# A change to a kernel

A Trainium2 kernel in raw Bass. Each change is traced through the code before it is run; then its result is given, and at the end why.

## The inputs

From the reference program:

~~~python
kernel_name = 'mk_macaron_d2_jaxref_r4_bed7a2'
~~~

The reference program's inputs, by name, type and shape:

~~~text
L0_attn_x: float32 [1, 4096, 256]
L0_attn_Wq: float32 [256, 256]
L0_attn_Wk: float32 [256, 256]
L0_attn_Wv: float32 [256, 256]
L0_attn_Wo: float32 [256, 256]
L0_attn_fmq_w: float32 [32, 32]
L0_attn_fmq_b: float32 [32]
L0_attn_fmk_w: float32 [32, 32]
L0_attn_fmk_b: float32 [32]
L0_attn_rms_w: float32 [32]
L0_ffn_router_w: float32 [8, 256]
L0_ffn_router_b: float32 [8]
L0_ffn_w_up: float32 [8, 512, 256]
L0_ffn_w_down: float32 [8, 256, 512]
L0_ffn_shared_w_up: float32 [1, 512, 256]
L0_ffn_shared_w_down: float32 [1, 256, 512]
L1_attn_Wqvk: float32 [256, 768]
L1_attn_Wo: float32 [256, 256]
L1_ffn_W_fc: float32 [1024, 256]
L1_ffn_W_proj: float32 [256, 1024]
~~~

## The kernel

This version passes the check below. Parts that the changes do not touch are left out, as marked.

~~~python
from contextlib import ExitStack
import concourse.bass as bass
from concourse import mybir
P = 128
D = 256
DC = D // P
EPS = 1e-5
F32 = mybir.dt.float32
F32R = mybir.dt.float32r
BF16 = mybir.dt.bfloat16
U32 = mybir.dt.uint32
ALU = mybir.AluOpType
# ... lines 13 to 23 left out
    def sb(self, name, shape, dt=F32):
        return self.ctx.enter_context(self.nc.sbuf_tensor(f"{self.stage}_{name}", shape, dt))
    def ps(self, name, shape, dt=F32):
        return self.ctx.enter_context(self.nc.psum_tensor(f"{self.stage}_{name}", shape, dt))
    def sem(self, name):
        self.sems.append(self.nc.alloc_semaphore(name=f"{self.stage}_{name}"))
        return self.sems[-1]
BLOCK = 512
BLOCKS = 23
CONSTANTS = ("ident", "cols", "iota")
def stats_buffers(s, T):
    return dict(
        raw=s.sb("ln_raw", [P, T, 6]), tmp=s.sb("ln_tmp", [P, 4, T]), mean=s.sb("ln_mean", [P, T]),
        var=s.sb("ln_var", [P, T]), std=s.sb("ln_std", [P, T]), rstd=s.sb("ln_rstd", [P, T]),
        raw_done=s.sem("ln_raw_done"), step=s.sem("ln_step"), var_done=s.sem("ln_var_done"),
        std_done=s.sem("ln_std_done"), rstd_done=s.sem("ln_rstd_done"))
def dve_stats(dve, x, T, ln, arrived=None):
    if arrived:
        share = T // len(arrived)
        for t in range(T):
            if t % share == 0:
                dve.wait_ge(arrived[t // share], 16)
            dve.bn_stats(ln["raw"][:, t, :], x[:, t, :]).then_inc(ln["raw_done"], 1)
    else:
        unroll = 8
        with dve.Fori(0, T // unroll) as i:
            for k in range(unroll):
                dve.bn_stats(ln["raw"][:, i * unroll + k, :], x[:, i * unroll + k, :]).then_inc(ln["raw_done"], 1)
    raw, tmp, step = ln["raw"], ln["tmp"], ln["step"]
    mean_sum, mean_diff, dev_sum, diff_sq = (tmp[:, k, :] for k in range(4))
    dve.wait_ge(ln["raw_done"], T)
    dve.tensor_tensor(mean_sum, raw[:, :, 1], raw[:, :, 4], ALU.add).then_inc(step, 1)
# ... lines 56 to 58 left out
    dve.tensor_scalar(ln["mean"][:, :], mean_sum, 0.5, None, ALU.mult).then_inc(step, 1)
    dve.scalar_tensor_tensor(out=diff_sq, in0=mean_diff, scalar=0.25, in1=mean_diff,
                             op0=ALU.mult, op1=ALU.mult).then_inc(step, 1)
    dve.wait_ge(step, 5)
    dve.scalar_tensor_tensor(out=ln["var"][:, :], in0=dev_sum, scalar=1.0 / D, in1=diff_sq,
                             op0=ALU.mult, op1=ALU.add).then_inc(ln["var_done"], 1)
    dve.wait_ge(ln["std_done"], 1)
    dve.reciprocal(ln["rstd"][:, :], ln["std"][:, :]).then_inc(ln["rstd_done"], 1)
    dve.wait_ge(ln["rstd_done"], 1)
def act_std(act, ln, eps_col):
    act.wait_ge(ln["var_done"], 1)
    act.activation(ln["std"][:, :], ln["var"][:, :], ACT.Sqrt, bias=eps_col).then_inc(ln["std_done"], 1)
def dve_normalise(dve, out, x, ln, t):
    return dve.tensor_scalar(out, x[:, t, :], ln["mean"][:, bass.ds(t, 1)], ln["rstd"][:, bass.ds(t, 1)],
                             ALU.subtract, ALU.mult)
def load_x(sp, core, x_dram, x_in, const_dram, const_in):
    T = core["T"]
# ... lines 76 to 82 left out
def stage_route(nc, core, stage, x1, x2, xn, route, router, weights, load=None):
    T, x = core["T"], core["x"]
    RING = 4
    G = T // RING
    E = router["E"]
    with ExitStack() as ctx:
        s = Scope(nc, ctx, stage)
        ln = stats_buffers(s, T)
        tr = [s.ps(f"tr{k}", [P, DC, P]) for k in range(RING)]
        xn_ready, tr_done = s.sem("xn_ready"), s.sem("tr_done")
        x1_done, x2_done = s.sem("x1_done"), s.sem("x2_done")
# ... lines 94 to 107 left out
        before = s.sb("before", [P, P])
# ... lines 109 to 111 left out
        slot = s.sb("slot", [P, 2, T])
# ... lines 113 to 161 left out
        def _(dve):
            dve_stats(dve, x, T, ln, x_in)
            if load:
                dve.wait_ge(const_in, 16 * len(CONSTANTS))
            for t in range(RING):
                dve_normalise(dve, xn[:, t, :], x, ln, t).then_inc(xn_ready, 1)
# ... lines 168 to 171 left out
            for t in range(T):
                dve.wait_ge(x1_done, t + 1)
                dve.tensor_tensor(x2[:, :, t * P:(t + 1) * P], tr[t % RING][:, :, :],
                                  x1[:, :, t * P:(t + 1) * P].bitcast(F32), ALU.subtract).then_inc(x2_done, 1)
                if t + RING < T:
                    dve_normalise(dve, xn[:, t + RING, :], x, ln, t + RING).then_inc(xn_ready, 1)
# ... lines 178 to 201 left out
            dve.tensor_scalar(route["share"][:, 0, :], half[:, :], 0.5, None, ALU.mult).then_inc(wstep, 1)
            dve.wait_ge(wstep, 4)
            dve.tensor_tensor(route["share"][:, 1, :], ex[:, :], route["share"][:, 0, :], ALU.mult).then_inc(wstep, 1)
# ... lines 205 to 207 left out
            n, shift = 1, 1
            while shift < T:
                a, b = run[(n - 1) % 2], run[n % 2]
                dve.wait_ge(sstep, n)
                dve.tensor_tensor(b[:, T:2 * T, :], a[:, T:2 * T, :], a[:, T - shift:2 * T - shift, :], ALU.add).then_inc(sstep, 1)
                n, shift = n + 1, shift * 2
# ... lines 214 to 216 left out
            dve.tensor_scalar(fills[:, :], iota[:, 0:E], float(BLOCK), None, ALU.mult).then_inc(sstep, 1)
# ... lines 218 to 225 left out
            for k, shift in enumerate((1, 2, 4)):
                a, b = ends[k % 2], ends[(k + 1) % 2]
                dve.wait_ge(sstep, n)
                dve.tensor_tensor(b[:, E:2 * E], a[:, E:2 * E], a[:, E - shift:2 * E - shift], ALU.add).then_inc(sstep, 1)
                n += 1
            dve.wait_ge(sstep, n)
            dve.tensor_scalar(base[:, :], ends[1][:, E - 1:2 * E - 1], float(BLOCK), None, ALU.mult).then_inc(sstep, 1)
# ... lines 233 to 239 left out
            for k in range(2):
                dve.tensor_tensor(pick[:, k, :, :], pick[:, k, :, :], at_slot[:, :, :], ALU.mult).then_inc(sstep, 1)
# ... lines 242 to 247 left out
            dve.tensor_copy(route["slot"][:, :, :], slot[:, :, :]).then_inc(sstep, 1)
        @block.scalar
        def _(act):
            if load:
                act.wait_ge(const_in, 16 * len(CONSTANTS))
            act_std(act, ln, core["cols"][:, 0:1])
# ... lines 254 to 257 left out
            for t in range(T):
                act.wait_ge(tr_done, t + 1)
# ... lines 260 to 266 left out
        def _(pe):
            def transposes(t):
                pe.wait_ge(xn_ready, t + 1)
                for c in range(DC):
                    mm = pe.transpose(tr[t % RING][:, c, :], xn[:, t, c * P:(c + 1) * P], core["ident"][:, :])
                mm.then_inc(tr_done, 1)
# ... lines 273 to 288 left out
            for t in range(T):
                pe.wait_ge(x2_done, t + 1)
# ... lines 291 to 306 left out
def stage_experts(nc, core, stage, x1, x2, xn, route, first_up, first_dn, up_dram, dn_dram, NE, gather):
    T, x = core["T"], core["x"]
    F = up_dram.shape[2] // DC
    FT = F // P
    TT = BLOCK // P
    G = T // TT
    N = BLOCK
    slots_x, slots_y = route["slots_x"], route["slots_y"]
    with ExitStack() as ctx:
        s = Scope(nc, ctx, stage)
        (raw_up, _, up1, up2), (raw_dn, _, dn1, dn2) = first_up, first_dn
        h = s.sb("h", [P, FT, N])
        h1, h2 = s.sb("h1", [P, FT, N], F32R), s.sb("h2", [P, FT, N], F32R)
# ... lines 320 to 322 left out
        y_out = [xn[:, k * TT:(k + 1) * TT, :] for k in range(2)]
        RING = 8
        y_in = [xn[:, 2 * TT + 2 * k:2 * TT + 2 * k + 2, :] for k in range(RING)]
        hp = [s.ps(f"hp{f}", [P, N]) for f in range(FT)]
# ... lines 327 to 330 left out
        y_got = [s.sem(f"y_got{k}") for k in range(RING)]
        up1_done, up_split, dn1_done, dn_split = (s.sem(n) for n in ("up1_done", "up_split", "dn1_done", "dn_split"))
        hp_ready, act_done, h_split, yp_ready = (s.sem(n) for n in ("hp_ready", "act_done", "h_split", "yp_ready"))
        y_taken, tr_done, xb1_done, xb2_done = (s.sem(n) for n in ("y_taken", "tr_done", "xb1_done", "xb2_done"))
        half_added, added = s.sem("half_added"), s.sem("added")
        block = ctx.enter_context(nc.Block())
        @block.sync
        def _(sp):
            sp.wait_ge(scattered, 16 * 2 * T)
            def store(j):
                sp.wait_ge(y_taken, (G + j) * 2 + 2)
                out = slots_y[j * N:(j + 1) * N, :].rearrange("(t p) d -> p t d", p=P)
                sp.dma_start(out, y_out[j % 2]).then_inc(stored[j % 2], 16)
            for j in range(BLOCKS):
                e = sp.value_load(route["expert"][0:1, j:j + 1], min_val=0, max_val=NE - 2)
                if j >= 2:
                    sp.wait_ge(tr_done, j - 1)
# ... lines 348 to 351 left out
                sp.dma_start(raw_up[:, :], up_dram[bass.ds(e, 1), :, :].rearrange("e p n -> (e p) n")).then_inc(up_in, 16)
# ... lines 353 to 356 left out
                sp.dma_start(raw_dn[:, :], dn_dram[bass.ds(e, 1), :, :].rearrange("e p n -> (e p) n")).then_inc(dn_in, 16)
            store(BLOCKS - 2)
            store(BLOCKS - 1)
            if not gather:
# ... lines 361 to 363 left out
        def _(pool):
            for t in range(T):
                for k in range(2):
                    at = bass.IndirectOffsetOnAxis(ap=route["slot"][:, k, t:t + 1], axis=0)
                    pool.indirect_dma_start(slots_x[:, :], at, xn[:, t, :], None).then_inc(scattered, 16)
            for j in range(BLOCKS):
                n = G + j
                pool.wait_ge(up_in, 16 * (j + 1))
                pool.wait_ge(hp_ready, n * FT)
# ... lines 373 to 380 left out
            if gather:
                for k in range(2):
                    pool.wait_ge(stored[k], 16 * ((BLOCKS + 1 - k) // 2))
            for t in range(T if gather else 0):
                if t >= RING:
                    pool.wait_ge(added, t - RING + 1)
                for k in range(2):
                    at = bass.IndirectOffsetOnAxis(ap=route["slot"][:, k, t:t + 1], axis=0)
                    pool.indirect_dma_start(y_in[t % RING][:, k, :], None, slots_y[:, :], at).then_inc(y_got[t % RING], 16)
        @block.tensor
        def _(pe):
            def ups(n, parts, first):
                for f in range(FT):
                    if not first:
                        pe.wait_ge(act_done, n * FT + f + 1 - FT)
                    k = 0
                    for w, v in parts:
                        for c in range(DC):
                            mm = pe.matmul(hp[f][:, :], w[:, c * F + f * P:c * F + (f + 1) * P], v[c],
# ... lines 400 to 402 left out
            def down(t, f):
                for k, (a, b) in enumerate(((h1, dn1), (h1, dn2), (h2, dn1))):
                    mm = pe.matmul(yp[t // 2][:, t % 2, :], a[:, f, t * P:(t + 1) * P], b[:, f * D:(f + 1) * D],
                                   start=(f == 0 and k == 0), stop=(f == FT - 1 and k == 2))
                return mm
            def downs(n, first):
                for f in range(FT - 1):
                    pe.wait_ge(h_split, n * FT + f + 1)
# ... lines 411 to 414 left out
                pe.wait_ge(h_split, n * FT + FT)
                for u in range(2):
                    down(2 * u, FT - 1)
                for u in range(2):
                    for f in range(FT):
                        mm = down(2 * u + 1, f)
                    mm.then_inc(yp_ready, 1)
            def transposes(j, k):
# ... lines 423 to 428 left out
                mm.then_inc(tr_done, 1)
# ... lines 430 to 446 left out
        def _(act):
            def silus(n, first):
                for f in range(FT):
                    act.wait_ge(hp_ready, n * FT + f + 1)
                    if not first:
                        act.wait_ge(h_split, n * FT + f + 1 - FT)
                    act.activation(h[:, f, :], hp[f][:, :], ACT.Silu)
                    act.activation(h1[:, f, :], hp[f][:, :], ACT.Silu).then_inc(act_done, 1)
            def turned_out(j, k):
                act.wait_ge(tr_done, j + 1)
# ... lines 457 to 472 left out
        def _(dve):
            def splits(n):
                for f in range(FT):
                    dve.wait_ge(act_done, n * FT + f + 1)
# ... lines 477 to 482 left out
            for g in range(G):
                splits(g)
                for u in range(2):
                    dve.wait_ge(yp_ready, g * 2 + u + 1)
                    for i in range(2):
                        tile = x[:, g * TT + 2 * u + i, :]
                        mm = dve.scalar_tensor_tensor(out=tile, in0=yp[u][:, i, :], scalar=0.5, in1=tile,
                                                      op0=ALU.mult, op1=ALU.add)
# ... lines 491 to 496 left out
            for t in range(T if gather else 0):
                y = y_in[t % RING]
                dve.wait_ge(y_got[t % RING], 32 * (t // RING + 1))
                dve.scalar_tensor_tensor(out=y[:, 0, :], in0=y[:, 0, :], scalar=route["share"][:, 0, t:t + 1], in1=x[:, t, :],
                                         op0=ALU.mult, op1=ALU.add).then_inc(half_added, 1)
                dve.wait_ge(half_added, t + 1)
                dve.scalar_tensor_tensor(out=x[:, t, :], in0=y[:, 1, :], scalar=route["share"][:, 1, t:t + 1], in1=y[:, 0, :],
                                         op0=ALU.mult, op1=ALU.add).then_inc(added, 1)
def stage_spikes(nc, core, stage, x1, x2, fc, pj, out_dram=None, late=None):
    T, x = core["T"], core["x"]
    STEPS, BETA, THRESHOLD = 5, 0.9, 1.0
    F = fc[0].shape[1] // DC
    FT = F // P
    HT, UT = 4, 3
    TT = 4
    N = TT * P
    groups = [(t, TT) for t in range(0, T - TT, TT)] + [(T - TT, TT // 2), (T - TT // 2, TT // 2)]
    G = len(groups)
    L = 2 + 3 * (STEPS - 1)
    Y_READ = L - 3
    RING = 8
    EARLY = (3, 4, 6, 7)
# ... lines 519 to 530 stand in the diff
        h1, h2 = s.sb("h1", [P, HT, N], F32R), s.sb("h2", [P, HT, N], F32R)
        y, mem, leak, spk = (s.sb(n, [P, TT, D]) for n in ("y", "mem", "leak", "spk"))
        hp = [s.ps(f"hp{f}", [P, N]) for f in range(UT)]
        trp = s.ps("trp", [P, N])
        yp = [s.ps(f"yp{k}", [P, TT, D]) for k in range(2)]
        weights_in = [s.sem(f"weights_in{n}") for n in range(4)]
        cast_done, split_done = s.sem("cast_done"), s.sem("split_done")
        xn_ready, tr_done, x1_done, x2_done = (s.sem(n) for n in ("xn_ready", "tr_done", "x1_done", "x2_done"))
        hp_ready, relu_done, act_done, h_split = (s.sem(n) for n in ("hp_ready", "relu_done", "act_done", "h_split"))
        h_used, y_ready, neuron, stored = s.sem("h_used"), s.sem("y_ready"), s.sem("neuron"), s.sem("stored")
        block = ctx.enter_context(nc.Block())
        halves = []
        for half in range(2):
            for (w_raw, src, first, second), c in ((fc, DC), (pj, 1)):
# ... lines 545 to 551 stand in the diff
            k = f - (2 if g == 0 else 1)
            return groups[g + 1][0] + k if g + 1 < G and 0 <= k < groups[g + 1][1] else None
        @block.sync
        def _(sp):
            for n, (w_raw, src, _, _) in enumerate(halves):
                sp.dma_start(w_raw, src).then_inc(weights_in[n], 16)
            if out_dram is not None:
                ov = out_dram.rearrange("(t p) d -> p t d", p=P)
                for g, (at, tiles) in enumerate(groups):
                    sp.wait_ge(neuron, g * L + L)
                    sp.dma_start(ov[:, at:at + tiles, :], x[:, at:at + tiles, :]).then_inc(stored, 16)
                sp.wait_ge(stored, 16 * G)
        @block.tensor
        def _(pe):
# ... lines 566 to 572 stand in the diff
            def up(g, f):
                n = g * FT + f
                tile, tiles = groups[g]
                cols = slice(tile % (2 * TT) * P, (tile % (2 * TT) + tiles) * P)
                if f == 0:
                    pe.wait_ge(x2_done, tile + tiles)
                if g == 0 and f % HT == 0:
# ... lines 580 to 583 left out
                for w, v in ((fc[2], x1), (fc[2], x2), (fc[3], x1)):
                    if k == 4 and g == 0 and f % HT == 0:
                        pe.wait_ge(split_done, 2 * (f // HT) + 1)
                    for c in range(DC):
                        at = c * F + f * P
                        mm = pe.matmul(hp[n % UT][:, 0:tiles * P], w[:, at:at + P], v[:, c, cols], start=(k == 0), stop=(k == 5))
                        k += 1
                mm.then_inc(hp_ready, 1)
            def down(g, f):
                n = g * FT + f
# ... lines 594 to 598 left out
                for t in range(groups[g][1]):
                    for k, (a, b) in enumerate(((h1, pj[2]), (h1, pj[3]), (h2, pj[2]))):
                        mm = pe.matmul(yp[g % 2][:, t, :], a[:, f % HT, t * P:(t + 1) * P], b[:, f * D:(f + 1) * D],
                                       start=(f == 0 and k == 0 and t % 2 == 0), stop=(f == FT - 1 and k == 2),
# ... lines 603 to 608 left out
            for g in range(G):
                for f in range(FT):
# ... lines 611 to 613 left out
                    elif 2 <= f < FT - 2:
                        up(g, f + 2)
                    elif f >= FT - 2 and g + 1 < G:
                        up(g + 1, f - FT + 2)
                    if next_tile(g, f) is not None:
                        transposes(next_tile(g, f))
                    down(g, f)
        @block.scalar
        def _(act):
            def cast(n):
                act.wait_ge(weights_in[n], 16)
                w_raw, _, first, _ = halves[n]
                act.activation(first, w_raw, ACT.Copy).then_inc(cast_done, 1)
# ... lines 627 to 632 stand in the diff
                act.wait_ge(hp_ready, n + 1)
                if n >= 2:
                    act.wait_ge(act_done, n - 1)
                act.activation(r[:, n % 2, 0:cols], hp[n % UT][:, 0:cols], ACT.Relu).then_inc(relu_done, 1)
                act.wait_ge(relu_done, n + 1)
                if n >= HT:
                    act.wait_ge(h_split, n + 1 - HT)
                act.activation(h[:, n % HT, 0:cols], r[:, n % 2, 0:cols], ACT.Square)
                if n >= HT:
                    act.wait_ge(h_used, n + 1 - HT)
                act.activation(h1[:, n % HT, 0:cols], r[:, n % 2, 0:cols], ACT.Square).then_inc(act_done, 1)
            def copy_y(g):
                act.wait_ge(h_used, (g + 1) * FT)
                if g:
                    act.wait_ge(neuron, (g - 1) * L + 3)
                tiles = groups[g][1]
# ... lines 649 to 658 stand in the diff
                for f in range(FT):
                    if f == 0:
                        if g:
                            copy_y(g - 1)
                        squares(g, 2)
                        squares(g, 3)
                    elif 2 <= f < FT - 2:
                        squares(g, f + 2)
                    elif f >= FT - 2 and g + 1 < G:
# ... lines 668 to 691 stand in the diff
                if n >= HT:
                    pool.wait_ge(h_used, n + 1 - HT)
                cols = groups[g][1] * P
                pool.tensor_tensor(h2[:, n % HT, 0:cols], h[:, n % HT, 0:cols], h1[:, n % HT, 0:cols].bitcast(F32),
# ... lines 696 to 715 stand in the diff
                if late:
                    share, y_row = late[2], y_in[t % RING]
                    dve.wait_ge(y_got[t % RING], 32 * (t // RING + 1))
                    dve.scalar_tensor_tensor(out=y_row[:, 0, :], in0=y_row[:, 0, :], scalar=share[:, 0, t:t + 1], in1=x[:, t, :],
                                             op0=ALU.mult, op1=ALU.add).then_inc(half_added, 1)
                    dve.wait_ge(half_added, t + 1)
                    dve.scalar_tensor_tensor(out=x[:, t, :], in0=y_row[:, 1, :], scalar=share[:, 1, t:t + 1], in1=y_row[:, 0, :],
                                             op0=ALU.mult, op1=ALU.add).then_inc(added, 1)
                    dve.wait_ge(added, t + 1)
                dve.bn_stats(raw[:, t, :], x[:, t, :]).then_inc(raw_done, 1)
            def part_var(q):
                at = slice(q * TT, (q + 1) * TT)
                mean_sum, mean_diff, dev_sum, diff_sq = (tmp[:, n, at] for n in range(4))
                dve.wait_ge(raw_done, (q + 1) * TT)
                dve.tensor_tensor(mean_sum, raw[:, at, 1], raw[:, at, 4], ALU.add).then_inc(ln_step, 1)
# ... lines 731 to 737 stand in the diff
                dve.wait_ge(ln_step, 6 * q + 6)
                dve.tensor_tensor(var[:, at], dev_sum, diff_sq, ALU.add).then_inc(var_done, 1)
            def split(n):
                dve.wait_ge(cast_done, n + 1)
                w_raw, _, first, second = halves[n]
                dve.tensor_tensor(second, w_raw, first.bitcast(F32), ALU.subtract).then_inc(split_done, 1)
            def rest(t):
                dve.wait_ge(x1_done, t + 1)
# ... lines 746 to 755 stand in the diff
                dve.wait_ge(y_ready, g + 1)
                return dve.tensor_scalar(rows(spk, g), rows(y, g), THRESHOLD, None, ALU.is_gt)
            def decay(k):
                return lambda g: dve.scalar_tensor_tensor(out=rows(leak, g), in0=rows(mem if k > 1 else y, g), scalar=BETA,
                                                          in1=rows(yp[g % 2], g), op0=ALU.mult, op1=ALU.add)
            def reset(k):
                return lambda g: dve.scalar_tensor_tensor(out=rows(mem, g), in0=rows(mem if k > 1 else y, g),
# ... lines 763 to 767 left out
            def add_to_x(g):
                at, tiles = groups[g]
                xg = x[:, at:at + tiles, :]
                return dve.scalar_tensor_tensor(out=xg, in0=rows(spk, g), scalar=0.5 / STEPS, in1=xg,
                                                op0=ALU.mult, op1=ALU.add)
# ... lines 773 to 778 left out
                    dve.wait_ge(neuron, g * L + k)
                chain[k](g).then_inc(neuron, 1)
            def neuron_steps(g, lo, hi):
                for k in range(lo, hi):
                    neuron_step(g, k)
            def part(q):
                for t in range(q * TT, (q + 1) * TT):
# ... lines 786 to 808 stand in the diff
                for k in range(TT):
                    neuron_steps(g - 1, done, EARLY[k])
# ... lines 811 to 817 stand in the diff
                    part_var(g + 3)
                neuron_steps(g - 1, done, L)
            neuron_steps(G - 1, 0, L)
def wait_if(eng, sem, value):
    if not isinstance(value, int) or value > 0:
        eng.wait_ge(sem, value)
def stage_linear_attention(nc, core, stage, ins, slots_y, slot, share):
    T, x = core["T"], core["x"]
    H, DV, DF = 8, 32, 64
    NP = H // 2
    SCALE = DF ** -0.5
    with ExitStack() as ctx:
        s = Scope(nc, ctx, stage)
        RING, PART, AHEAD = 8, 4, 6
        y_in = [s.sb(f"y_in{k}", [P, 2, D]) for k in range(RING)]
        raw, tmp = s.sb("ln_raw", [P, T, 6]), s.sb("ln_tmp", [P, 4, T])
        ln = dict(mean=s.sb("ln_mean", [P, T]), rstd=s.sb("ln_rstd", [P, T]))
        var = s.sb("ln_var", [P, T])
        y_got = [s.sem(f"y_got{k}") for k in range(RING)]
        half_added, added, raw_done, ln_step, var_done, rstd_done = (s.sem(n) for n in (
            "half_added", "added", "raw_done", "ln_step", "var_done", "rstd_done"))
# ... lines 839 to 845 left out
        xn, xT = s.sb("xn", [P, 2, D]), s.sb("xT", [P, 2, DC, P])
# ... lines 847 to 849 left out
        S = s.sb("S", [P, NP, 2 * DV])
        o, sq, on, oT = s.sb("o", [P, 2, D]), s.sb("sq", [P, 2, D]), s.sb("on", [P, 2, D]), s.sb("oT", [P, DC, P])
        ss, ms, rs = s.sb("ss", [P, 2, H]), s.sb("ms", [P, 2, H]), s.sb("rs", [P, 2, H])
        half_neg = s.sb("half_neg", [P, H])
        bank0, bank4 = s.ps("bank0", [P, 512]), s.ps("bank4", [P, 512])
        trp, vp = bank0[:, 0:D].rearrange("p (c q) -> p c q", c=DC), bank0[:, D:2 * D]
# ... lines 856 to 861 left out
        w_in, fm_in, zeroed, prep, half_set = (s.sem(n) for n in ("w_in", "fm_in", "zeroed", "prep", "half_set"))
        wf_ready, wf_done = s.sem("wf_ready"), s.sem("wf_done")
        names = ("xn_ready", "tr_done", "xT_done", "q_ready", "k_ready", "v_ready", "q_done", "k_done", "v_done",
# ... lines 865 to 889 left out
        def _(pool):
            pool.memset(half_neg[:, :], -0.5).then_inc(half_set, 1)
            pool.wait_ge(half_set, 1)
            def gather(t):
                if t >= RING:
                    pool.wait_ge(added, t - RING + 1)
                for k in range(2):
                    at = bass.IndirectOffsetOnAxis(ap=slot[:, k, t:t + 1], axis=0)
                    pool.indirect_dma_start(y_in[t % RING][:, k, :], None, slots_y[:, :], at).then_inc(y_got[t % RING], 16)
            def part_rstd(q):
                at = slice(q * PART, (q + 1) * PART)
                pool.wait_ge(var_done, q + 1)
                pool.tensor_tensor(ln["rstd"][:, at], var[:, at], half_neg[:, 0:PART], ALU.pow).then_inc(rstd_done, 1)
            for t in range(RING):
                gather(t)
            part_rstd(0)
            for t in range(T):
                if t + RING < T:
                    gather(t + RING)
                pool.wait_ge(m["ms_done"], t + 1)
                wait_if(pool, m["on_done"], t - 1)
                pool.tensor_tensor(rs[:, t % 2, :], ms[:, t % 2, :], half_neg[:, :], ALU.pow).then_inc(m["rs_done"], 1)
# ... lines 912 to 914 left out
        def _(pe):
# ... lines 916 to 924 left out
            def x_transposes(t, k):
                pe.wait_ge(m["xn_ready"], t + 1)
                wait_if(pe, m["v_done"], t)
                for c in range(DC):
                    mm = pe.transpose(trp[:, c, :], xn[:, k, c * P:(c + 1) * P], core["ident"][:, :])
                mm.then_inc(m["tr_done"], 1)
# ... lines 931 to 1011 left out
        def _(act):
            for n, src in enumerate((qp, kp)):
# ... lines 1014 to 1016 left out
                act.activation(w_feat[n][:, :, :, 1, :], src[:, :, :].rearrange("p (c j) (h e) -> p c (j h) e", c=DC, e=32),
                               ACT.Copy, scale=-1.0).then_inc(wf_done, 1)
            act.wait_ge(prep, 3)
            def front(t, k):
                act.wait_ge(m["tr_done"], t + 1)
                wait_if(act, m["v_ready"], t - 1)
                act.activation(xT[:, k, :, :], trp, ACT.Copy).then_inc(m["xT_done"], 1)
                wait_if(act, m["o_ready"], t - 1)
                act.wait_ge(m["q_ready"], t + 1)
                act.activation(qf[:, k, :, :], qp[:, :, :], ACT.Exp, bias=b_col[0][:, 0:1]).then_inc(m["q_done"], 1)
                act.wait_ge(m["k_ready"], t + 1)
                act.activation(kf[:, k, :, :], kp[:, :, :], ACT.Exp, bias=b_col[1][:, 0:1]).then_inc(m["k_done"], 1)
# ... lines 1029 to 1031 left out
            def o_out(t, k):
                act.wait_ge(m["o_ready"], t + 1)
                wait_if(act, m["on_done"], t - 1)
                act.activation(o[:, k, :], op[:, :], ACT.Copy, scale=SCALE).then_inc(m["o_done"], 1)
                act.activation(sq[:, k, :], op[:, :], ACT.Square, scale=SCALE).then_inc(m["sq_done"], 1)
# ... lines 1037 to 1046 left out
        def _(dve):
# ... lines 1048 to 1051 left out
            def add_rows(t):
                y = y_in[t % RING]
                dve.wait_ge(y_got[t % RING], 32 * (t // RING + 1))
                dve.scalar_tensor_tensor(out=y[:, 0, :], in0=y[:, 0, :], scalar=share[:, 0, t:t + 1], in1=x[:, t, :],
                                         op0=ALU.mult, op1=ALU.add).then_inc(half_added, 1)
                dve.wait_ge(half_added, t + 1)
                dve.scalar_tensor_tensor(out=x[:, t, :], in0=y[:, 1, :], scalar=share[:, 1, t:t + 1], in1=y[:, 0, :],
                                         op0=ALU.mult, op1=ALU.add).then_inc(added, 1)
                dve.wait_ge(added, t + 1)
                dve.bn_stats(raw[:, t, :], x[:, t, :]).then_inc(raw_done, 1)
                if t % PART == PART - 1:
                    part_var(t // PART)
            def part_var(q):
                at = slice(q * PART, (q + 1) * PART)
                mean_sum, mean_diff, dev_sum, diff_sq = (tmp[:, n, at] for n in range(4))
                dve.wait_ge(raw_done, (q + 1) * PART)
                dve.tensor_tensor(mean_sum, raw[:, at, 1], raw[:, at, 4], ALU.add).then_inc(ln_step, 1)
                dve.tensor_tensor(mean_diff, raw[:, at, 1], raw[:, at, 4], ALU.subtract).then_inc(ln_step, 1)
                dve.tensor_tensor(dev_sum, raw[:, at, 2], raw[:, at, 5], ALU.add).then_inc(ln_step, 1)
                dve.wait_ge(ln_step, 6 * q + 3)
                dve.tensor_scalar(ln["mean"][:, at], mean_sum, 0.5, None, ALU.mult).then_inc(ln_step, 1)
                dve.scalar_tensor_tensor(out=diff_sq, in0=mean_diff, scalar=0.25, in1=mean_diff,
                                         op0=ALU.mult, op1=ALU.mult).then_inc(ln_step, 1)
                dve.tensor_scalar(dev_sum, dev_sum, 1.0 / D, EPS, ALU.mult, ALU.add).then_inc(ln_step, 1)
                dve.wait_ge(ln_step, 6 * q + 6)
                dve.tensor_tensor(var[:, at], dev_sum, diff_sq, ALU.add).then_inc(var_done, 1)
            def normalise(t):
                dve.wait_ge(rstd_done, t // PART + 1)
                dve_normalise(dve, xn[:, t % 2, :], x, ln, t).then_inc(m["xn_ready"], 1)
            for t in range(AHEAD):
                add_rows(t)
                if t == PART - 1:
                    for k in range(2):
                        normalise(k)
            dve.wait_ge(w_in, 16 * 8)
            for n in range(2):
                dve.tensor_tensor(b_col[n][:, :], b_raw[n][:, :], core["cols"][:, 1:2], ALU.mult).then_inc(prep, 1)
            dve.tensor_scalar(wo[:, :, :], wo_raw[:, :, :], rms[:, 0:1], None, ALU.mult).then_inc(prep, 1)
# ... lines 1090 to 1094 left out
            def mask(t, k):
                wait_if(dve, m["o_ready"], t - 1)
                for half in range(2):
                    dve.wait_ge(m["a_ready"], t * 2 + half + 1)
                    dve.tensor_tensor(am[:, k, 4 * half:4 * half + 4, :], ap[half][:, :, :],
                                      keep[:, :].unsqueeze(1).broadcast_to([P, 4, P]), ALU.mult).then_inc(m["masked"], 1)
# ... lines 1101 to 1113 left out
            def norm_a(t, k):
# ... lines 1115 to 1117 left out
                dve.tensor_scalar(ms[:, k, :], ss[:, k, :], 1.0 / DV, EPS, ALU.mult, ALU.add).then_inc(m["ms_done"], 1)
            def norm_b(t, k):
                dve.wait_ge(m["rs_done"], t + 1)
                dve.tensor_tensor(on[:, k, :].rearrange("p (h e) -> p h e", e=DV),
                                  o[:, k, :].rearrange("p (h e) -> p h e", e=DV),
                                  rs[:, k, :].unsqueeze(2).broadcast_to([P, H, DV]), ALU.mult).then_inc(m["on_done"], 1)
            v_out(0, 0)
            def step(t, k, has_next, has_two):
                first = isinstance(t, int) and t == 0
                mask(t, k)
                if has_two:
                    normalise(t + 2)
# ... lines 1130 to 1144 left out
def stage_softmax_attention(nc, core, stage, ins):
    T = core["T"]
    Tok = T * P
    H, HD = 16, 16
# ... lines 1149 to 1158 left out
def softmax_project(nc, core, stage, ins, qk_parts, v, H, HD):
    T, x = core["T"], core["x"]
    TT = 4
    G = T // TT
    N = TT * P
    with ExitStack() as ctx:
        s = Scope(nc, ctx, stage)
        ln = stats_buffers(s, T)
        w = s.sb("w", [P, DC, 3 * D])
        xn, xT = s.sb("xn", [P, 2, D]), s.sb("xT", [P, 2, DC, N])
        parts = [s.sb(f"parts{j}", [P, 2, N], F32R) for j in range(4)]
        trp = [s.ps(f"trp{k}", [P, DC, P]) for k in range(2)]
# ... lines 1171 to 1174 left out
        names = ("xn_ready", "tr_done", "xT_done", "q_ready", "part1", "part2", "v_ready", "v_done")
# ... lines 1176 to 1178 left out
        def groups(eng, step):
# ... lines 1180 to 1185 left out
        def _(sp):
            sp.dma_start(w[:, :, :], ins["swqvk"].rearrange("p (c n) -> p c n", c=DC)).then_inc(w_in, 16)
            with sp.Fori(0, G) as g:
                for j in range(4):
                    sp.wait_ge(m["part2"], g * 4 + (j + 1))
                    dst = qk_parts[j // 2, :, (j % 2) * P:(j % 2 + 1) * P, bass.ts(g, N)]
# ... lines 1192 to 1195 left out
        def _(pe):
            pe.wait_ge(w_in, 16)
            def transposes(t, k):
                pe.wait_ge(m["xn_ready"], t + 1)
                wait_if(pe, m["xT_done"], t - 1)
                for c in range(DC):
                    mm = pe.transpose(trp[k][:, c, :], xn[:, k, c * P:(c + 1) * P], core["ident"][:, :])
                mm.then_inc(m["tr_done"], 1)
# ... lines 1204 to 1223 left out
            groups(pe, step)
        @block.scalar
        def _(act):
            act_std(act, ln, core["cols"][:, 0:1])
            def xT_out(t, k, gk, j):
                act.wait_ge(m["tr_done"], t + 1)
                act.activation(xT[:, gk, :, j * P:(j + 1) * P], trp[k][:, :, :], ACT.Copy).then_inc(m["xT_done"], 1)
# ... lines 1231 to 1242 left out
            groups(act, step)
        @block.vector
        def _(dve):
            dve_stats(dve, x, T, ln)
            def normalise(t, k):
                wait_if(dve, m["tr_done"], t - 1)
                dve_normalise(dve, xn[:, k, :], x, ln, t).then_inc(m["xn_ready"], 1)
            for t in range(TT):
                normalise(t, t % 2)
            def step(g, k, position):
                if position != "last":
                    normalise(g * TT + TT, 0)
                for j in range(4):
# ... lines 1256 to 1259 left out
                    if position != "last" and j < TT - 1:
                        normalise(g * TT + (TT + j + 1), (j + 1) % 2)
# ... lines 1262 to 1265 left out
            groups(dve, step)
def heads_plan(G, TG, LAG, LEAD):
    steps = [(g, kt) for g in range(G) for kt in range(TG * (g + 1))]
    NS, N = len(steps), TG * P
# ... lines 1270 to 1286 left out
        at, done, n = [[] for _ in steps], 0, 0
# ... lines 1288 to 1326 left out
def softmax_heads(nc, core, stage, ins, qk_parts, v, o_all, H, HD):
    T = core["T"]
# ... lines 1329 to 1332 left out
    N = TG * P
    M = HD + 1
    KA, KS = 3 * HD, 3 * HD + 2
    SCALE = float(D) ** -0.5
    P_RING, ST_RING, A_RING, LAG = 4, 3, 2, 2
    HN = N // 2
    steps, first, at, ends = heads_plan(G, TG, LAG, 10 * TG)
# ... lines 1340 to 1364 left out
    places = {(hp, hn): ring(hp, hn)[0] for hp in (False, True) for hn in (False, True)}
# ... lines 1366 to 1376 left out
    with ExitStack() as ctx:
# ... lines 1378 to 1416 left out
        def _(sp):
            for n, name in enumerate(("hide_qk2", "ident2")):
                sp.dma_start(mask_raw[:, n, :, :], ins[name]).then_inc(mask_in, 16)
            def load(pair, k, piece):
                cols = slice(piece * N, (piece + 1) * N)
                for h in range(2):
                    rows = bass.ds((pair * 2 + h) * HD, HD)
                    b = 64 * h
                    for n, part in enumerate((0, 0, 1)):
                        sp.dma_start(qs[k][b + n * HD:b + (n + 1) * HD, cols].bitcast(F32), qk_parts[0, part, rows, cols]).then_inc(qk_in[k], 16)
# ... lines 1427 to 1453 left out
        def _(pool):
# ... lines 1455 to 1464 left out
            def take_v(pair, k):
                if not (isinstance(pair, int) and pair < 2):
                    pool.wait_ge(m["pv_done"], pair * NS - NS)
                pool.tensor_tensor(vh[k][:, :, :, 0:HD], v[:, :, bass.ds(pair * 2, 2), :],
# ... lines 1469 to 1479 left out
            def normalise(pair, g, place):
                n = pair * G + g
                k = g % 2
                pool.wait_ge(m["a_free"], place + 1 + A_RING)
                pool.wait_ge(m["rden_done"], n + 1)
                pool.tensor_tensor(o_all[:, g * TG:(g + 1) * TG, bass.ds(pair * 2, 2), :], og[k][:, :, :, 0:HD],
                                   rden[k][:, :, :, :].broadcast_to([P, TG, 2, HD]), ALU.mult).then_inc(m["norm_done"], 1)
# ... lines 1487 to 1498 left out
            def body(pair, k, half, has_prev, has_next):
                for i, items in enumerate(at):
# ... lines 1501 to 1503 left out
                    for item in here(items, has_prev, has_next):
# ... lines 1505 to 1507 left out
                        if kind == "out":
                            normalise(pair + rel, a, ring_base(pair) + places[has_prev, has_next][item])
# ... lines 1510 to 1514 left out
        def _(pe):
# ... lines 1516 to 1540 left out
            def gather(pair, g, place, slot, count):
                pe.wait_ge(m["a_free"], place + 1)
                pe.wait_ge(m["op_out"], pair * G + g + 1)
                for j in range(2):
                    mm = pe.transpose(ap[slot][:, 0, j * P:(j + 1) * P], op_sb[g % 2][:, j * P:(j + 1) * P], core["ident"][:, :])
                mm.then_inc(m["a_ready"], count)
# ... lines 1547 to 1621 left out
        def _(act):
# ... lines 1623 to 1627 left out
            def exps(pair, k, i):
# ... lines 1629 to 1632 left out
                for h in range(2):
                    if h:
                        act.wait_ge(m["s_ready"], pair * (2 * NS) + 2 * i + 2)
                    act.activation(p[i % P_RING][:, h, lo:N], st[(2 * i + h) % ST_RING][:, lo:N], ACT.Exp,
                                   scale=SCALE).then_inc(m["exp_done"], 1)
# ... lines 1638 to 1706 left out
def softmax_output(nc, core, stage, ins, o_all, H, HD):
    T, x = core["T"], core["x"]
    with ExitStack() as ctx:
# ... lines 1710 to 1712 left out
        trp = [s.ps(f"trp{k}", [P, DC, P]) for k in range(4)]
        yp = [s.ps(f"yp{k}", [P, D]) for k in range(4)]
        w_in = s.sem("w_in")
        m = {n: s.sem(n) for n in ("tr_done", "oT_done", "y_ready", "x_done")}
# ... lines 1717 to 1721 left out
        def _(pe):
            def transposes(t):
# ... lines 1724 to 1727 left out
                mm.then_inc(m["tr_done"], 1)
# ... lines 1729 to 1740 left out
        def _(act):
            for t in range(T):
                act.wait_ge(m["tr_done"], t + 1)
                wait_if(act, m["y_ready"], t - 3)
                act.activation(oT[:, t % 4, :, :], trp[t % 4][:, :, :], ACT.Copy).then_inc(m["oT_done"], 1)
# ... lines 1746 to 1751 left out
def build(nc, ins, out_dram):
    Tok = ins["x"].shape[0]
    T = Tok // P
    with ExitStack() as ctx:
        s = Scope(nc, ctx, "core")
        NE = ins["up"].shape[0]
        core = dict(T=T, x=s.sb("x", [P, T, D]), ident=s.sb("ident", [P, P]), cols=s.sb("cols", [P, 4]),
                    iota=s.sb("iota", [P, 32]))
        slot, share = s.sb("slot", [P, 2, T], U32), s.sb("share", [P, 2, T])
        slots_x, slots_y = (nc.dram_tensor(n, (BLOCKS * BLOCK, D), F32, kind="Internal").ap() for n in ("slots_x", "slots_y"))
        for n, kind in enumerate(STAGES):
            if kind in ("moe", "spike"):
                with ExitStack() as parts:
# ... lines 1765 to 1772 left out
                    if kind == "moe":
                        xn = sp.sb("xn", [P, T, D])
# ... lines 1775 to 1778 left out
                        stage_experts(nc, core, f"experts{n}", x1, x2, xn, route, *weights, ins["up"], ins["dn"], NE,
                                      gather=False)
# ... lines 1781 to 1846 left out
~~~

## The check

Each version is built for the chip and then run in the instruction-level simulator with its race detector on. The run must end, and the outputs must be finite and agree with the reference within bounds. A version can fail by a data race, a semaphore race, a deadlock, NaN or inf, wrong values, a read of memory that it has not written, or a refusal by the build. The simulator fills memory that was never written with NaN and refuses most reads of bytes that still belong to an earlier tile.

## Change 1, to the kernel above

~~~diff
--- before.py
+++ after.py
@@ -519,12 +519,12 @@
     with ExitStack() as ctx:
         s = Scope(nc, ctx, stage)
         raw, tmp, var = s.sb("ln_raw", [P, T, 6]), s.sb("ln_tmp", [P, 4, T]), s.sb("ln_var", [P, T])
-        ln = dict(mean=s.sb("ln_mean", [P, T]), rstd=s.sb("ln_rstd", [P, T]))
+        less_mean, rstd, shift = (s.sb(n, [P, T]) for n in ("ln_less_mean", "ln_rstd", "ln_shift"))
         half_neg = s.sb("half_neg", [P, TT])
         y_in = [s.sb(f"y_in{k}", [P, 2, D]) for k in range(RING)] if late else None
         y_got = [s.sem(f"y_got{k}") for k in range(RING)]
-        half_added, added, raw_done, ln_step, var_done, rstd_done, half_set = (s.sem(n) for n in (
-            "half_added", "added", "raw_done", "ln_step", "var_done", "rstd_done", "half_set"))
+        half_added, added, raw_done, ln_step, var_done, rstd_done, shift_done, half_set = (s.sem(n) for n in (
+            "half_added", "added", "raw_done", "ln_step", "var_done", "rstd_done", "shift_done", "half_set"))
         xn = s.sb("xn", [P, TT, D])
         r = s.sb("r", [P, 2, N])
         h = s.sb("h", [P, HT, N])
@@ -545,7 +545,7 @@
                 halves.append(tuple(w.rearrange("p (c n) -> p c n", c=c)[:, :, half * (DC * F // c // 2):(half + 1) * (DC * F // c // 2)]
                                     for w in (w_raw[:, :], src, first[:, :], second[:, :])))
         def turned(t):
-            return [trp, *hp][t][:, 0:DC * P] if t < TT else trp[:, 0:DC * P]
+            return [trp, *hp][t][:, 0:DC * P] if t < TT else trp[:, t % 2 * DC * P:(t % 2 + 1) * DC * P]
         def columns(t):
             return slice(t % (2 * TT) * P, (t % (2 * TT) + 1) * P)
         def next_tile(g, f):
@@ -566,7 +566,7 @@
             def transposes(t):
                 pe.wait_ge(xn_ready, t + 1)
                 if t >= TT:
-                    pe.wait_ge(x2_done, t)
+                    pe.wait_ge(x2_done, t - 1)
                 for c in range(DC):
                     mm = pe.transpose(turned(t)[:, c * P:(c + 1) * P], xn[:, t % TT, c * P:(c + 1) * P], core["ident"][:, :])
                 mm.then_inc(tr_done, 1)
@@ -627,6 +627,13 @@
             def turned_out(t):
                 act.wait_ge(tr_done, t + 1)
                 act.activation(x1[:, :, columns(t)], turned(t).rearrange("p (c n) -> p c n", c=DC), ACT.Copy).then_inc(x1_done, 1)
+            def normalise(t):
+                if t < T:
+                    act.wait_ge(shift_done, t // TT + 1)
+                    if t >= TT:
+                        act.wait_ge(tr_done, t - TT + 1)
+                    act.activation(xn[:, t % TT, :], x[:, t, :], ACT.Identity, bias=shift[:, t:t + 1],
+                                   scale=rstd[:, t:t + 1]).then_inc(xn_ready, 1)
             def squares(g, f):
                 n = g * FT + f
                 cols = groups[g][1] * P
@@ -649,10 +656,14 @@
                 act.activation(y[:, 0:tiles, :], yp[g % 2][:, 0:tiles, :], ACT.Copy).then_inc(y_ready, 1)
             cast(0)
             for t in range(TT):
+                normalise(t)
+            for t in range(TT):
                 turned_out(t)
             cast(1)
             squares(0, 0)
             squares(0, 1)
+            for t in range(TT, 2 * TT):
+                normalise(t)
             cast(2)
             cast(3)
             for g in range(G):
@@ -668,24 +679,26 @@
                         squares(g + 1, f - FT + 2)
                     if next_tile(g, f) is not None:
                         turned_out(next_tile(g, f))
+                        normalise(next_tile(g, f) + TT)
             copy_y(G - 1)
         @block.gpsimd
         def _(pool):
             pool.memset(half_neg[:, :], -0.5).then_inc(half_set, 1)
             pool.wait_ge(half_set, 1)
-            def gather(t):
+            def gather(t, k):
                 if late and t < T:
                     slots_y, slot, _ = late
-                    if t >= RING:
+                    if k == 0 and t >= RING:
                         pool.wait_ge(added, t - RING + 1)
-                    for k in range(2):
-                        at = bass.IndirectOffsetOnAxis(ap=slot[:, k, t:t + 1], axis=0)
-                        pool.indirect_dma_start(y_in[t % RING][:, k, :], None, slots_y[:, :], at).then_inc(y_got[t % RING], 16)
+                    at = bass.IndirectOffsetOnAxis(ap=slot[:, k, t:t + 1], axis=0)
+                    pool.indirect_dma_start(y_in[t % RING][:, k, :], None, slots_y[:, :], at).then_inc(y_got[t % RING], 16)
             def part_rstd(q):
                 if q * TT < T:
                     at = slice(q * TT, (q + 1) * TT)
                     pool.wait_ge(var_done, q + 1)
-                    pool.tensor_tensor(ln["rstd"][:, at], var[:, at], half_neg[:, :], ALU.pow).then_inc(rstd_done, 1)
+                    pool.tensor_tensor(rstd[:, at], var[:, at], half_neg[:, :], ALU.pow).then_inc(rstd_done, 1)
+                    pool.wait_ge(rstd_done, q + 1)
+                    pool.tensor_tensor(shift[:, at], less_mean[:, at], rstd[:, at], ALU.mult).then_inc(shift_done, 1)
             def rest(g, f):
                 n = g * FT + f
                 pool.wait_ge(act_done, n + 1)
@@ -696,20 +709,21 @@
                                    ALU.subtract).then_inc(h_split, 1)
             for q in range(2):
                 for t in range(q * TT, (q + 1) * TT):
-                    gather(t)
+                    for k in range(2):
+                        gather(t, k)
                 part_rstd(q)
             for g in range(G):
                 for f in range(FT):
                     rest(g, f)
                     if g == 0:
-                        gather(2 * TT + f)
-                        if f == FT - 2:
+                        for k in range(2):
+                            gather(2 * TT + f, k)
+                        if f == FT - 1:
                             part_rstd(2)
                     else:
-                        if f == (2 if g == 1 else 0):
+                        gather((g + 3) * TT + f // 2, f % 2)
+                        if f == (4 if g == 1 else 1):
                             part_rstd(g + 2)
-                        if f % 2 == 0:
-                            gather((g + 3) * TT + f // 2)
         @block.vector
         def _(dve):
             def arrive(t):
@@ -731,7 +745,7 @@
                 dve.tensor_tensor(mean_diff, raw[:, at, 1], raw[:, at, 4], ALU.subtract).then_inc(ln_step, 1)
                 dve.tensor_tensor(dev_sum, raw[:, at, 2], raw[:, at, 5], ALU.add).then_inc(ln_step, 1)
                 dve.wait_ge(ln_step, 6 * q + 3)
-                dve.tensor_scalar(ln["mean"][:, at], mean_sum, 0.5, None, ALU.mult).then_inc(ln_step, 1)
+                dve.tensor_scalar(less_mean[:, at], mean_sum, -0.5, None, ALU.mult).then_inc(ln_step, 1)
                 dve.scalar_tensor_tensor(out=diff_sq, in0=mean_diff, scalar=0.25, in1=mean_diff,
                                          op0=ALU.mult, op1=ALU.mult).then_inc(ln_step, 1)
                 dve.tensor_scalar(dev_sum, dev_sum, 1.0 / D, EPS, ALU.mult, ALU.add).then_inc(ln_step, 1)
@@ -746,10 +760,6 @@
                 at = columns(t)
                 dve.tensor_tensor(x2[:, :, at], turned(t).rearrange("p (c n) -> p c n", c=DC), x1[:, :, at].bitcast(F32),
                                   ALU.subtract).then_inc(x2_done, 1)
-            def normalise(t):
-                if t < T:
-                    dve.wait_ge(rstd_done, t // TT + 1)
-                    dve_normalise(dve, xn[:, t % TT, :], x, ln, t).then_inc(xn_ready, 1)
             def rows(tile, g):
                 return tile[:, 0:groups[g][1], :]
             def first(g):
@@ -786,23 +796,16 @@
                     arrive(t)
                 part_var(q)
             part(0)
-            for t in range(TT):
-                normalise(t)
             split(0)
             for t in range(TT):
                 rest(t)
             split(1)
             part(1)
-            for t in range(TT, 2 * TT):
-                normalise(t)
             split(2)
             split(3)
             for k in range(TT):
-                arrive(2 * TT + k)
                 rest(TT + k)
-            part_var(2)
-            for k in range(TT):
-                normalise(2 * TT + k)
+            part(2)
             part(3)
             for g in range(1, G):
                 done = 0
@@ -811,7 +814,6 @@
                     done = EARLY[k]
                     if g + 1 < G and k < groups[g + 1][1]:
                         rest(groups[g + 1][0] + k)
-                        normalise(groups[g + 1][0] + k + TT)
                     if (g + 3) * TT < T:
                         arrive((g + 3) * TT + k)
                 if (g + 3) * TT < T:
~~~

### Trace

1. The diff, hunk by hunk.
- Buffers: `ln` gives way to `less_mean`, `rstd`, `shift`, each [P, T]; semaphore `shift_done` is new.
- `turned(t)` for t >= TT picks half `t % 2` of PSUM `trp`.
- `transposes(t)` waits `x2_done` for t - 1 instead of t.
- ACT gains `normalise(t)`, which waits `shift_done` and `tr_done`, writes `xn` and increments `xn_ready`.
- ACT issues it for t 0..3, then 4..7, then for `next_tile(g, f) + TT` inside the loop.
- Pool: `gather(t, k)` issues one row DMA; `part_rstd` adds the `shift` product; `part_rstd(2)` moves from `f == FT - 2` to `f == FT - 1`; later parts move to f = 4 (g = 1) or f = 1.
- DVE: the mean takes factor -0.5; `normalise` and its calls go; `part(2)` replaces the interleaved arrivals.

2. Buffers and arithmetic. `less_mean` is -0.5 * mean_sum, so `shift` = -mean * rstd, and ACT forms rstd * x + shift, which equals (x - mean) * rstd. Identity takes per-partition scale and bias operands, which the Trainium skill's ScalarE page allows. The Pool multiply reads and writes SBUF only, which is legal there. The extra [P, T] tensor is small.

3. Who writes before the first read? `less_mean` is written by DVE ahead of `dve.wait_ge(ln_step, 6 * q + 6)` and the `var_done` increment. Pool waits `var_done` q + 1, so that write is covered. `pool.wait_ge(rstd_done, q + 1)` orders the power before the product across Pool instructions. ACT waits `shift_done` at `t // TT + 1`, which covers both `shift` and `rstd`. Does x itself arrive in time? `bn_stats` for those rows follows `added` and `raw_done`, which precede `var_done`; closed by that chain.

4. Reuse of `xn`. `normalise(t)` for t >= 4 waits `tr_done` t - 3, so the transpose that read slot t % 4 at t - 4 has finished. For t = 4 the value is 1, for t = 8 it is 5. Closed.

5. `trp` halves. `trp` is [P, 512] F32, 2048 bytes, one bank. Transposes of t = 4 go to columns 0..255 and t = 5 to columns 256..511. Can PE write one half while another engine reads the other? `transposes(5)` waits `xn_ready` 6 and `x2_done` 4. The reads of tile 4, `turned_out(4)` on ACT and `rest(4)` on DVE, produce `x1_done` 5 and `x2_done` 5, which that wait does not require. `xn_ready` 6 comes from `normalise(5)`, issued before the ACT loop, so it does not cover them either. The PSUM page of the Trainium skill says a PE write beside an ACT or DVE read of the same bank and quadrant collides even at disjoint columns. The printed lines leave these accesses without a direct order; some waits in `up` and `down` are left out. This is a possible bank conflict, depending on when the accesses meet.

6. What are T and FT? In g = 0 Pool gathers `2 * TT + f` over f, then for g = 1 gathers from `(1 + 3) * TT` = 16, so f must cover 8..15: FT = 8. The later form `f // 2, f % 2` fills four tiles in eight steps, which agrees. The group structure and `part(3)` need T of at least 16, so tile 8 exists.

7. ACT program order, first trips.
- `cast(0)`, `normalise(0..3)`, `turned_out(0..3)`, `cast(1)`, `squares(0, 0)`, `squares(0, 1)`, `normalise(4..7)`, `cast(2)`, `cast(3)`.
- g = 0, f = 0: `squares(0, 2)`, `squares(0, 3)`.
- f = 1: `next_tile(0, 1)` has k = -1, so None; no printed branch issues squares.
- f = 2: `squares(0, 4)`; `next_tile(0, 2)` has k = 0, tile 4; `turned_out(4)`, then `normalise(8)`.
Each square increments `act_done` once, so `act_done` can reach 5 before `normalise(8)`.

8. What does `normalise(8)` need? `act.wait_ge(shift_done, t // TT + 1)` is 8 // 4 + 1 = 3. `shift_done` 1 and 2 come from `part_rstd(0)` and `part_rstd(1)` before the Pool loop. The third comes from `part_rstd(2)`, under `if f == FT - 1`, thus f = 7 of g = 0.

9. Pool program order in g = 0: `rest(0, f)`, two gathers, then `part_rstd(2)` only at f = 7. `rest(0, f)` opens with `pool.wait_ge(act_done, n + 1)`. For f = 4 it needs 5, which `squares(0, 4)` supplies. For f = 5 it needs 6, which comes from `squares(0, 5)`. ACT issues `squares(0, 5)` at f = 3, after `normalise(8)` in the same in-order queue. Could another increment of `act_done` or `shift_done` break this? The printed increments are the final activation of `squares` and the product in `part_rstd`; no other supplies them. Hence ACT waits for Pool's third `shift_done`, and Pool waits at `rest(0, 5)` for ACT's sixth `act_done`. The cycle closes.

10. Did the former placement have this cycle? Formerly `normalise(8)` stood on DVE, so ACT never waited for `rstd_done` and could go on to `squares(0, 5)` and beyond while DVE waited. Moving the wait to ACT ahead of the squares is what joins the two queues. The `part_rstd` at f = 6 instead of 7 would not alter it, since `rest(0, 6)` also needs more than five squares.

11. Remaining places. `part(3)` on DVE needs gathers 12..15; gather 13 follows `rest(0, 5)`, so DVE also stalls in `part(3)` behind Pool. The later placements (`f == 4` for g = 1, `f == 1` afterwards) are never reached.

12. Weighing. The cycle ACT `normalise(8)` -> `shift_done` 3 -> Pool `rest(0, 5)` -> `act_done` 6 -> ACT `squares(0, 5)` holds on every schedule. The bank conflict of step 5 can occur before it, since `transposes(5)` may issue while tile 4 is read, but it hangs on timing and on left-out waits. The certain fault ranks first: the kernel is expected to stop in a deadlock in the spike stage.

Verdict before the run: it deadlocks (chance of passing: 2 in 100).

### Result

The version failed with a data race.

~~~text
PsumBankConflict: PSUM bank conflict (core 0): Activation READ(spikes3_trp) and the earlier PE WRITE(spikes3_trp) both use PSUM bank 3, partitions 0-31, and nothing orders them: the earlier instruction is PE instruction #6880 and engine Activation is only synchronized with PE instructions through #6860.
Prior Instruction I-13263 :  PE Matmult out=[dt.float32@spikes3_trp_set+384:[[512, 128], [1, 128]]] in=[dt.float32@core_ident_set:[[128, 128], [1, 128]], dt.float32@spikes3_xn_set+384:[[1024, 128], [1, 128]]] start_tensor_calc=True stop_tensor_calc=True is_transpose=True tile_size=(128, 128) tile_position=(0, 0)  update:S[spikes3_tr_done]++1
Current Instruction I-14716 : ACT Activation wait:S[spikes3_tr_done]>=5 out=[dt.float32r@spike3_xT1_set+512:[[2048, 128], [1024, 2], [1, 128]]] in=[dt.float32@spikes3_trp_set:[[512, 128], [1, 256]], 0, 1, 0] func=ActivationFunctionType.Copy  update:S[spikes3_x1_done]++1
~~~

## Trying a fix

Step 5 found it: PE's write at trp+384 from xn+384 is tile 5, ACT's read behind `tr_done` >= 5 is tile 4, both in bank 3. `x2_done` >= t orders them; spare banks are lacking. Steps 8 and 9's cycle is mended too, with its twin at g = 1.

~~~diff
--- before.py
+++ after.py
@@ -567,5 +567,5 @@
                 pe.wait_ge(xn_ready, t + 1)
                 if t >= TT:
-                    pe.wait_ge(x2_done, t - 1)
+                    pe.wait_ge(x2_done, t)
                 for c in range(DC):
                     mm = pe.transpose(turned(t)[:, c * P:(c + 1) * P], xn[:, t % TT, c * P:(c + 1) * P], core["ident"][:, :])
@@ -680,5 +680,9 @@
                     if next_tile(g, f) is not None:
                         turned_out(next_tile(g, f))
-                        normalise(next_tile(g, f) + TT)
+                        if g:
+                            normalise(next_tile(g, f) + TT)
+                    if g == 0 and f == FT - 1:
+                        for t in range(2 * TT, 3 * TT):
+                            normalise(t)
             copy_y(G - 1)
         @block.gpsimd
@@ -723,5 +727,5 @@
                     else:
                         gather((g + 3) * TT + f // 2, f % 2)
-                        if f == (4 if g == 1 else 1):
+                        if f == (2 if g == 1 else 1):
                             part_rstd(g + 2)
         @block.vector
~~~

`x2_done` >= t covers both reads of tile t - 1. Tiles 8 to 11 are normalised after `squares(1, 1)`, when `act_done` can pass 8 and `part_rstd(2)` needs nothing further from ACT. For g = 1, `part_rstd(3)` needs `act_done` 11 of the 12 already supplied. Later groups need 2 squares, issued one group earlier. The remaining risk is a left-out wait; a pass is likely. Chance of passing: 86 in 100.

The patched version passed the check.

The pass shows that no deadlock remains and that both readers of tile t - 1 are ordered before PE's write. It does not show the cycles of steps 8 and 9 or at g = 1 by themselves, as no run tested those hunks alone; the patched version was not run on a chip. The patch cures the fault. The two halves of `trp` stay but no longer let `transposes(t)` overlap reads of tile t - 1.

## Why change 1 failed

The rule comes from the message and from the PSUM page of the Trainium skill: two engines must not be in one bank and quadrant at once, even at disjoint columns. Before the change `pe.wait_ge(x2_done, t)` gave that order, since `rest(t - 1)` itself waits for `x1_done` t. On a chip, where the accesses overlap, the page reports `PSUM_COLLISION` and mostly wrong data for the reader.

The trace in hindsight. Step 5 found the exact pair but called it "a possible bank conflict, depending on when the accesses meet". The detector asks for an order, not a meeting in time. Step 12 then ranked the deadlock first.

On ACT, `turned_out(next_tile(g, f))` stands before `normalise(next_tile(g, f) + TT)`, so the unordered read of tile 4 comes before the wait that hangs. The message shows that PE had reached the write of `transposes(5)` by then.

Step 11 is false: DVE does not reach `part(3)`. It stops in `rest(5)`, which needs `x1_done` 6 from `turned_out(5)`, queued behind `normalise(8)`. `part(2)` follows `rest(7)`, so `shift_done` 3 cannot come; this is a second cycle that no step named. Step 3 has one order wrong, without harm to its conclusion: `bn_stats` does not follow `raw_done`, it increments it.

The deadlock of step 9 is sound by the code, but no run showed it. The patched version lacks both cycles: it issues `normalise` for tiles 8 to 11 at `g == 0 and f == FT - 1`, after tiles 4 to 7 are turned out and `squares(0, 7)` is issued.

To carry over. When one PSUM bank is split into halves and a wait is loosened, check that PE's write is still ordered with every other engine's access to the same bank and quadrant, whichever half it touches. When two faults are found and one engine takes part in both, place both in that engine's queue before ranking them.
